# A change to a kernel

A Trainium2 kernel in raw Bass. Each change is traced through the code before it is run; then its result is given, and at the end why.

## The inputs

From the reference program:

~~~python
kernel_name = 'mk_decoder_postln_d1_seqx_r4_6172a6'
~~~

The reference program's inputs, by name, type and shape:

~~~text
x: float32 [1, 2048, 256]
ctx_1024: float32 [1, 1601, 256]
L0_attn_u: float32 [256, 16]
L0_attn_v: float32 [256, 16]
L0_attn_decay_logit: float32 [16]
L0_attn_alpha_logit: float32 [16]
L0_attn_k_base_gate_logit: float32 []
L0_attn_k_base_kernel: float32 [4]
L0_attn_proj_w: float32 [256, 256]
L0_attn_proj_b: float32 [256]
L0_attn_norm1_w: float32 [256]
L0_attn_norm2_w: float32 [256]
L0_attn_mlp_w1: float32 [256, 1024]
L0_attn_mlp_b1: float32 [1024]
L0_attn_mlp_w2: float32 [1024, 256]
L0_attn_mlp_b2: float32 [256]
L0_xattn_Wq: float32 [256, 256]
L0_xattn_Wk: float32 [256, 256]
L0_xattn_Wv: float32 [256, 256]
L0_xattn_gru_wi: float32 [768, 256]
L0_xattn_gru_wh: float32 [768, 256]
L0_xattn_gru_bi: float32 [768]
L0_xattn_gru_bh: float32 [768]
L0_xattn_slot_norm_w: float32 [256]
L0_xattn_input_norm_w: float32 [256]
L0_ffn_router_w: float32 [256, 8]
L0_ffn_router_b: float32 [8]
L0_ffn_expert_bias: float32 [8]
L0_ffn_w1: float32 [8, 256, 1024]
L0_ffn_b1: float32 [8, 1024]
L0_ffn_w2: float32 [8, 1024, 256]
L0_ffn_b2: float32 [8, 256]
~~~

## The kernel

This version passes the check below. Parts that the changes do not touch are left out, as marked.

~~~python
from contextlib import ExitStack
import concourse.bass as bass
from concourse import mybir
F32 = mybir.dt.float32
F32R = mybir.dt.float32r
I32 = mybir.dt.int32
ALU = mybir.AluOpType
ACT = mybir.ActivationFunctionType
AX_X = mybir.AxisListType.X
P = 128
T = 2048
D = 256
DH = D // P
NT = T // P
CH = 512
NC = T // CH
TPC = CH // P
R = 16
# ... lines 19 to 22 left out
FT = F // P
M = 1601
MT = -(-M // P)
MROWS = [min(P, M - m * P) for m in range(MT)]
ITERS = 3
NE = 8
# ... lines 29 to 31 left out
NEWTON = 3
RSQRT_STEPS = 2 + 3 * NEWTON
def bc(ap, axis, n):
    return ap.unsqueeze(axis).broadcast_to([*ap.shape[:axis], n, *ap.shape[axis:]])
class Chain:
    def __init__(self, eng, sem, base=0):
        self.eng, self.sem, self.n, self.base = eng, sem, 0, base
    def step(self, ins):
        self.n += 1
        ins.then_inc(self.sem, 1)
        self.eng.wait_ge(self.sem, self.base + self.n)
    def mark(self, ins):
        self.n += 1
        ins.then_inc(self.sem, 1)
        return self.base + self.n
# ... lines 47 to 50 left out
        chain.step(v.scalar_tensor_tensor(out=tmp, in0=y, scalar=-0.5, in1=y, op0=ALU.mult, op1=ALU.mult))
        chain.step(v.tensor_tensor(tmp, tmp, x, ALU.mult))
        chain.step(v.scalar_tensor_tensor(out=y, in0=tmp, scalar=1.5, in1=y, op0=ALU.add, op1=ALU.mult))
def three_pass(pe, out, w_hi, w_lo, x_hi, x_lo, start, stop):
    pe.matmul(out, w_hi, x_lo, start=start, stop=False)
    pe.matmul(out, w_lo, x_hi, start=False, stop=False)
    return pe.matmul(out, w_hi, x_hi, start=False, stop=stop)
def decay_attention_and_mlp(nc, io, shared):
    ident, ones, sT = shared["ident"], shared["ones"], shared["sT"]
    with ExitStack() as ctx:
        def sb(name, shape, dt=F32):
            return ctx.enter_context(nc.sbuf_tensor(name, shape, dt))
        def sem(name):
            return ctx.enter_context(nc.semaphore(name))
        bank = [ctx.enter_context(nc.psum_tensor(f"a_bank{i}", [P, CH], F32)) for i in range(8)]
# ... lines 66 to 104 left out
        S = sb("a_S", [P, 4, D])
# ... lines 106 to 115 left out
        vchain, achain, gchain = sem("a_vchain"), sem("a_achain"), sem("a_gchain")
        squares, zeroed, gammas, expos, coef_ok = (sem(f"a_{n}") for n in ("squares", "zeroed", "gammas", "expos", "coef_ok"))
# ... lines 118 to 126 left out
        def chunk(c):
            return slice(c * CH, (c + 1) * CH)
# ... lines 129 to 193 left out
        def _(act):
# ... lines 195 to 238 left out
            def high_part(c):
                for h in range(DH):
                    act.wait_ge(hT_mm, DH * c + h + 1)
                    act.activation(hT_hi[:, h, chunk(c % 3)], bank[2 + (c % 2) * 2 + h][:], ACT.Copy,
                                   scale=cols[:, 2 + h:3 + h]).then_inc(hT_hi_ok, 1)
# ... lines 244 to 251 left out
            for c in range(NC):
                for f in range(FT):
# ... lines 254 to 257 left out
                    act.activation(g32[:, f % 2], bank[6 + f % 2][:], ACT.Gelu_apprx_tanh,
                                   bias=cols[:, 4 + f:5 + f]).then_inc(gelu_ok, 1)
# ... lines 260 to 272 left out
        def _(v):
# ... lines 274 to 303 left out
            for g in range(2):
# ... lines 305 to 307 left out
                sq = qk_sq[:, ts].rearrange("p t a r -> p (t a) r")
# ... lines 309 to 391 left out
        def _(pe):
# ... lines 393 to 402 left out
            for t in range(NT + 2):
                if t == 0:
                    pe.wait_ge(cats, 2)
                if t < NT:
# ... lines 407 to 409 left out
                    pe.transpose(bank[t % 2][0:96, P:2 * P], kcat[:, t].rearrange("p s r -> p (s r)"),
                                 ident[:]).then_inc(turned, 1)
# ... lines 412 to 472 left out
            for c in range(NC):
# ... lines 474 to 489 left out
                for j in range(TPC):
# ... lines 491 to 493 left out
                    for f in range(FT):
                        pe.wait_ge(g_ok, c * FT + f + 1)
                        last = three_pass(pe, bank[t % 2][:, 0:D], g_hi[:, f, j * P:(j + 1) * P], g_lo[:, f, j * P:(j + 1) * P],
                                          w2_hi[:, f], w2_lo[:, f], f == 0, f == FT - 1)
                    last.then_inc(y_mm, 1)
            turn_x1(NC - 2)
            turn_x1(NC - 1)
def cross_attention(nc, io, shared):
# ... lines 502 to 508 stand in the diff
        def sem(name, stack=ctx):
            return stack.enter_context(nc.semaphore("x_" + name))
        psum = ctx.enter_context(nc.psum_tensor("x_psum", [P, 8, CH], F32))
        bank = [psum[:, i] for i in range(8)]
        w1 = shared["w1"] = nc.alloc_sbuf_tensor_at("w1", [P, NE, DH, F], F32, offset=-(-nc.sbuf_base // 32) * 32)
        kq_hi = sb("x_kq_hi", [P, DH, M], F32R)
        kq_lo = sb("x_kq_lo", [P, DH, M], F32R)
        v_hi = sb("x_v_hi", [P, MT, D], F32R)
        v_lo = sb("x_v_lo", [P, MT, D], F32R)
        E_beside = NE * DH * F // HALF - -(-2 * (DH * M + MT * D) // HALF)
        E_first = sb("x_E_first", [P, E_beside, HALF])
        sb("x_gap", [P, NE * DH * F - 2 * (DH * M + MT * D) - E_beside * HALF])
# ... lines 521 to 523 left out
        wh_lo = sb("x_wh_lo", [P, DH, G], F32R)
        rs16 = sb("x_rs16", [P, MT])
        bias = sb("x_bias", [P, 4 * DH])
        def hs(h):
            return slice(h * P, (h + 1) * P)
        def chunk(c):
# ... lines 530 to 546 stand in the diff
                if self.reused(c):
                    act.wait_ge(stat_mm, g - 1)
                act.activation(self.sq[c % 2], sT[:, :, chunk(c)], ACT.Square).then_inc(sq_ok, 1)
            def add_squares(self, pool, g, c):
                sq = self.sq[c % 2]
                pool.wait_ge(sq_ok, g + 1)
                pool.tensor_tensor(sq[:, 0], sq[:, 0], sq[:, 1], ALU.add).then_inc(sum_ok, 1)
            def square_sums(self, pe, g, c):
                pe.wait_ge(sum_ok, g + 1)
                if self.reused(c):
                    pe.wait_ge(diag_ok, g - 1)
                for j in range(TPC):
                    last = pe.matmul(bank[4 + c % 2][:, j:j + 1], self.sq[c % 2][:, 0, j * P:(j + 1) * P], ones[:, 0:1],
                                     start=True, stop=True)
                last.then_inc(stat_mm, 1)
            def rms(self, v, k, g, c):
                tiles = slice(c * TPC, (c + 1) * TPC)
                v.wait_ge(stat_mm, g + 1)
                k.step(v.tensor_scalar(st[:, 0, tiles], bank[4 + c % 2][:, 0:TPC], 1.0 / D, EPS_RMS, ALU.mult, ALU.add))
# ... lines 566 to 596 stand in the diff
        e = sb("x_e", [P, 2, HALF])
        p_hi = sb("x_p_hi", [P, 2, HALF], F32R)
        p_lo = sb("x_p_lo", [P, 2, HALF], F32R)
        acc = sb("x_acc", [P, T])
        rw = sb("x_rw", [P, NT])
        mx = sb("x_mx", [P, 2, NC + 2])
        inv = sb("x_inv", [P, MT, 3])
# ... lines 604 to 618 stand in the diff
        Q = 2 * MT
        def turn(q):
# ... lines 621 to 626 stand in the diff
            with act.Fori(0, ITERS) as it:
                def weights_hi(q):
                    half, m = turn(q)
                    n = MROWS[m]
                    src = e[0:n, m % 2] if half == 0 else E[m][0:n]
# ... lines 632 to 639 stand in the diff
                def updates_hi(c):
                    act.wait_ge(u_ok, it * NC + c + 1)
                    if c >= 2:
# ... lines 643 to 677 stand in the diff
                take_updates(3)
                updates_hi(0)
                for c in range(NC):
                    after = (it + 1) * NC + c - 1
                    if c + 1 < NC:
                        updates_hi(c + 1)
                    if c >= 1:
                        act.wait_ge(s_ok, it * GH + DH * c + 1)
                        norm.squares(act, after, c - 1)
                    for h in range(DH):
                        i = c * DH + h
                        r, z, arg, new = (gates[i % 2][:, j] for j in range(4))
                        act.wait_ge(r_mm, it * GH + i + 1)
# ... lines 691 to 698 stand in the diff
                        act.activation(new, arg, ACT.Tanh, bias=bias[:, 2 * DH + h:2 * DH + h + 1]).then_inc(n_ok, 1)
        @block.vector
# ... lines 701 to 715 stand in the diff
                    src = e[0:n, m % 2] if half == 0 else E[m][0:n]
                    v.wait_ge(p_hi_ok, it * Q + q + 1)
                    if q >= 2:
                        v.wait_ge(upd_mm, it * Q + q - 1)
# ... lines 720 to 775 stand in the diff
                    v.wait_ge(u_hi_ok, it * NC + c + 1)
                    v.tensor_tensor(u_lo[c % 2], U[c], u_hi[c % 2].bitcast(F32), ALU.subtract).then_inc(u_lo_ok, 1)
                updates_lo(0)
                norm_updates(2)
                norm_updates(3)
                for c in range(NC):
                    after = (it + 1) * NC + c - 1
                    if c + 1 < NC:
                        updates_lo(c + 1)
                    for h in range(DH):
                        i = c * DH + h
                        r, z, arg, new = (gates[i % 2][:, j] for j in range(4))
                        s = sT[:, h, chunk(c)]
                        v.wait_ge(hn_mm, it * GH + i + 1)
                        v.wait_ge(r_ok, it * GH + i + 1)
# ... lines 791 to 797 stand in the diff
                        v.wait_ge(in_mm, it * GH + i + 1)
                        v.tensor_tensor(arg, arg, bank[3], ALU.add).then_inc(arg_ok, 1)
                        v.wait_ge(n_ok, it * GH + i + 1)
# ... lines 801 to 814 stand in the diff
        def _(pool):
            with pool.Fori(0, ITERS) as it:
                norm.add_squares(pool, it * NC + NC - 1, NC - 1)
                for c in range(NC - 1):
                    norm.add_squares(pool, (it + 1) * NC + c, c)
        @block.tensor
        def _(pe):
            with pe.Fori(0, ITERS) as it:
                def update(q):
                    half, m = turn(q)
                    n = MROWS[m]
                    pe.wait_ge(p_lo_ok, it * Q + q + 1)
                    for c in range(2):
                        for h in range(DH):
                            b = (4 if half == 0 else 0) + DH * c + h
# ... lines 830 to 869 stand in the diff
                    updates = [(wi_hi, wi_lo, u_hi[c % 2][:, k], u_lo[c % 2][:, k], k) for k in range(DH)]
                    steps = slots * ("s" in parts) + updates * ("u" in parts)
                    for i, (w_hi, w_lo, x_hi, x_lo, k) in enumerate(steps):
                        if x_hi is updates[0][2]:
                            pe.wait_ge(u_lo_ok, it * NC + c + 1)
                        last = three_pass(pe, bank[b], w_hi[:, k, cols], w_lo[:, k, cols], x_hi, x_lo,
                                          i == 0, i == len(steps) - 1)
# ... lines 877 to 887 stand in the diff
                        if i > 0:
                            pe.wait_ge(r_ok, it * GH + i)
# ... lines 890 to 896 stand in the diff
                            norm.square_sums(pe, after, c - 1)
# ... lines 898 to 905 stand in the diff
    wi_hi, wi_lo, wh_hi, wh_lo, rs16, bias = (dest[n] for n in ("wi_hi", "wi_lo", "wh_hi", "wh_lo", "rs16", "bias"))
    G = 3 * D
    def sb(name, shape, dt=F32):
        return ctx.enter_context(nc.sbuf_tensor("y_" + name, shape, dt))
    def sem(name):
        return ctx.enter_context(nc.semaphore("y_" + name))
# ... lines 912 to 918 left out
    cols = sb("cols", [P, 2 * DH])
    bi = sb("bi", [P, 2 * 3 * DH])
    junk = sb("junk", [P, 2, D])
# ... lines 922 to 928 stand in the diff
    wkq_mm, wkq_ok, kq_mm, kq_hi_ok, kq_lo_ok = (sem(n) for n in ("wkq_mm", "wkq_ok", "kq_mm", "kq_hi_ok", "kq_lo_ok"))
    wi_mm, wi_hi_ok, wi_lo_ok, wh_hi_ok, wh_lo_ok = sem("wi_mm"), sem("wi_hi_ok"), sem("wi_lo_ok"), sem("wh_hi_ok"), sem("wh_lo_ok")
    FULL = MT - 1
    keys = [(h, c) for c in range(-(-M // CH)) for h in range(DH)]
    gru = [(h, n0, min(CH, G - n0)) for h in range(DH) for n0 in range(0, G, CH)]
    with nc.Block() as block:
        @block.sync
        def _(sp):
# ... lines 937 to 942 left out
            sp.dma_start(cx[0:MROWS[-1], FULL], io["ctx"][FULL * P:]).then_inc(ld_c, 16)
# ... lines 944 to 947 left out
        def _(pool):
            for c in range(FIRST):
                norm.add_squares(pool, c, c)
            pool.wait_ge(wh_hi_ok, 1)
            pool.tensor_tensor(wh_lo[:], whT[:], wh_hi[:].bitcast(F32), ALU.subtract).then_inc(wh_lo_ok, 1)
            pool.wait_ge(v_hi_ok, 2)
            pool.tensor_tensor(v_lo[:, VG[1]], v32[:, VG[1]], v_hi[:, VG[1]].bitcast(F32), ALU.subtract).then_inc(wh_lo_ok, 1)
            pool.wait_ge(wh_lo_ok, 2)
        @block.scalar
# ... lines 957 to 964 stand in the diff
                act.wait_ge(kq_mm, i + 1)
# ... lines 966 to 980 stand in the diff
            act.wait_ge(ld_g, 48)
            act.activation(wh_hi[:], whT[:], ACT.Copy).then_inc(wh_hi_ok, 1)
            act.wait_ge(v32_ok, MT)
            for g in range(2):
                act.activation(v_hi[:, VG[g]], v32[:, VG[g]], ACT.Copy).then_inc(v_hi_ok, 1)
            for i, (h, n0, n) in enumerate(gru):
                act.wait_ge(wi_mm, i + 1)
                act.activation(wi_hi[:, h, n0:n0 + n], bank[4 + i][:, 0:n], ACT.Copy,
                               scale=cols[:, h:h + 1]).then_inc(wi_hi_ok, 1)
        @block.vector
        def _(v):
            k = Chain(v, vchain)
            v.memset(cx[:, FULL], 0.0).then_inc(zeroed, 1)
            v.memset(st[:], 0.0).then_inc(s_ok, 1)
            v.wait_ge(s_ok, 1)
            norm.rms(v, k, 0, 0)
            norm.rms(v, k, 1, 1)
# ... lines 998 to 1001 left out
            def keys_lo(i):
                h, c = keys[i]
                n = min(CH, M - c * CH)
                v.wait_ge(kq_hi_ok, i + 1)
                v.scalar_tensor_tensor(out=kq_lo[:, h, c * CH:c * CH + n], in0=bank[KEY_BANKS[i % DEEP]][:, 0:n],
# ... lines 1007 to 1022 stand in the diff
            rsqrt_steps(v, k, rs[:], ss[:], tmp[:])
            for m in range(MT):
                v.tensor_scalar(v32[:, m], cx[:, m], rs[:, m:m + 1], None, ALU.mult).then_inc(v32_ok, 1)
            k.step(v.tensor_scalar(rs16[:], rs[:], float(D) ** -0.5, None, ALU.mult))
# ... lines 1027 to 1029 left out
            k.mark(v.tensor_tensor(v_lo[:, VG[0]], v32[:, VG[0]], v_hi[:, VG[0]].bitcast(F32), ALU.subtract))
            for i, (h, n0, n) in enumerate(gru):
                v.wait_ge(wi_hi_ok, i + 1)
                v.scalar_tensor_tensor(out=wi_lo[:, h, n0:n0 + n], in0=bank[4 + i][:, 0:n], scalar=cols[:, h:h + 1],
                                       in1=wi_hi[:, h, n0:n0 + n].bitcast(F32), op0=ALU.mult,
                                       op1=ALU.subtract).then_inc(wi_lo_ok, 1)
            k.mark(v.tensor_tensor(bias[:, 0:2 * DH], bi[:, 0:2 * DH], bi[:, 3 * DH:5 * DH], ALU.add))
            k.mark(v.tensor_copy(bias[:, 2 * DH:3 * DH], bi[:, 2 * DH:3 * DH]))
# ... lines 1038 to 1040 left out
        def _(pe):
# ... lines 1042 to 1048 left out
            norm.broadcast(pe, 0, 0)
            norm.square_sums(pe, 2, 2)
            pe.wait_ge(wkq_ok, DH)
            pe.wait_ge(ld_cT, 16)
            for i, (h, c) in enumerate(keys):
                if i == 1 or i == 3:
                    norm.broadcast(pe, (i + 1) // 2, (i + 1) // 2)
                n = min(CH, M - c * CH)
                if i >= DEEP:
                    pe.wait_ge(kq_lo_ok, i - DEEP + 1)
                for k in range(DH):
                    last = pe.matmul(bank[KEY_BANKS[i % DEEP]][:, 0:n], wkq[:, k, h * P:(h + 1) * P], cxT[:, k, c * CH:c * CH + n],
# ... lines 1061 to 1067 stand in the diff
                                     start=(k == 0), stop=(k == DH - 1))
                last.then_inc(wi_mm, 1)
SLOTS = 256
SH = SLOTS // P
TOP = 2
TILES = T * TOP // SLOTS + NE - 1
ROWS = TILES * SLOTS
PLACES = ROWS // P
assert PLACES <= P
SHIFT = SLOTS.bit_length() - 1
def layer_norm_factors(v, k, tiles, z, stats, mv, rs, tmp, nb, counted):
    sl = slice(tiles[0], tiles[-1] + 1)
    for t in tiles:
        mark = k.mark(v.bn_stats(stats[:, t], z[:, t]))
    v.wait_ge(k.sem, mark)
    for t in tiles:
        mark = k.mark(v.bn_aggr(mv[:, t], stats[:, t]))
    v.wait_ge(k.sem, mark)
    k.step(v.tensor_scalar(nb[:, sl], mv[:, sl, 1], EPS_LN, None, ALU.add))
    rsqrt_steps(v, k, rs[:, sl], nb[:, sl], tmp[:, sl])
    v.scalar_tensor_tensor(out=nb[:, sl], in0=mv[:, sl, 0], scalar=-1.0, in1=rs[:, sl], op0=ALU.mult,
                           op1=ALU.mult).then_inc(counted, 1)
def route(nc, io, shared):
    ident, ones, sT = shared["ident"], shared["ones"], shared["sT"]
    emap, token_of, row_of, gate = shared["emap"], shared["token_of"], shared["row_of"], shared["gate"]
    w2, b1, b2, ld_e = (shared[n] for n in ("w2", "b1", "b2", "ld_e"))
# ... lines 1094 to 1096 left out
    with ExitStack() as ctx:
        def sb(name, shape, dt=F32):
            return ctx.enter_context(nc.sbuf_tensor("r_" + name, shape, dt))
        def sem(name):
            return ctx.enter_context(nc.semaphore("r_" + name))
        bank = [ctx.enter_context(nc.psum_tensor(f"r_bank{i}", [P, CH], F32)) for i in range(8)]
# ... lines 1103 to 1107 left out
        rw = sb("rw", [P, DH, NE])
# ... lines 1109 to 1141 left out
        ld_r, consts, gchain, vchain = (sem(n) for n in ("ld_r", "consts", "gchain", "vchain"))
        turn_mm, z_ok, norm_ok, x2_ok, x2T_mm, x2T_ok, lg_mm, sub_ok, exp_ok = (
            sem(n) for n in ("turn_mm", "z_ok", "norm_ok", "x2_ok", "x2T_mm", "x2T_ok", "lg_mm", "sub_ok", "exp_ok"))
# ... lines 1145 to 1148 left out
        def _(sp):
# ... lines 1150 to 1153 left out
            sp.dma_start(rw[:], io["router_w"].rearrange("(c p) e -> p c e", p=P)).then_inc(ld_r, 16)
# ... lines 1155 to 1164 left out
        def _(pool):
# ... lines 1166 to 1181 left out
            for q in range(4):
                ks = quarter(q)
# ... lines 1184 to 1204 left out
        def _(v):
            k = Chain(v, vchain)
            for c in range(NC):
                tiles = list(range(c * TPC, (c + 1) * TPC))
# ... lines 1209 to 1269 left out
            for g in range(4):
                ks = quarter(g)
# ... lines 1272 to 1327 left out
def experts(nc, io, shared):
    ident, sT, emap = shared["ident"], shared["sT"], shared["emap"]
    token_of, row_of = shared["token_of"], shared["row_of"]
    w1, w2, b1, b2, ld_e = (shared[n] for n in ("w1", "w2", "b1", "b2", "ld_e"))
    FP = FT // 2
    with ExitStack() as ctx:
        def sb(name, shape, dt=F32):
            return ctx.enter_context(nc.sbuf_tensor("e_" + name, shape, dt))
        def sem(name):
            return ctx.enter_context(nc.semaphore("e_" + name))
        bank = [ctx.enter_context(nc.psum_tensor(f"e_bank{i}", [P, CH], F32)) for i in range(8)]
# ... lines 1339 to 1342 left out
        room = sT[:].rearrange("p c (a n) -> p (c a) n", n=CH)
# ... lines 1344 to 1410 left out
        def _(act):
# ... lines 1412 to 1418 left out
            def body(i, slot, n, first=False, last=False):
# ... lines 1420 to 1425 left out
                for f in range(FP):
# ... lines 1427 to 1429 left out
                    for a in range(2):
                        act.activation(g32[f % 2][:, a], bank[1 + f % 2][:, a * SLOTS:(a + 1) * SLOTS], ACT.Gelu,
                                       bias=b1[:, bass.ds(ex * FT + (2 * f + a), 1)]).then_inc(g32_ok, 1)
# ... lines 1433 to 1539 left out
def combine(nc, io, shared):
    gate, x2, yk, ld_back = shared["gate"], shared["rows_back"], shared["results_back"], shared["ld_back"]
    with ExitStack() as ctx:
        def sb(name, shape, dt=F32):
            return ctx.enter_context(nc.sbuf_tensor("c_" + name, shape, dt))
        def sem(name):
            return ctx.enter_context(nc.semaphore("c_" + name))
        stats, mv = sb("stats", [P, NT, 6]), sb("mv", [P, NT, 2])
        nb, rs, tmp = sb("nb", [P, NT]), sb("rs", [P, NT]), sb("tmp", [P, NT])
        vchain, gated, summed, norm_ok, out_ok, stored = (sem(n) for n in ("vchain", "gated", "summed", "norm_ok", "out_ok", "stored"))
        loaded, BEFORE = shared["loaded"], 16
        block = ctx.enter_context(nc.Block())
        def chunk(c):
            return slice(c * TPC, (c + 1) * TPC)
# ... lines 1554 to 1596 left out
def program(nc, io):
    with ExitStack() as ctx:
        def sb(name, shape, dt=F32):
            return ctx.enter_context(nc.sbuf_tensor(name, shape, dt))
        shared = {"ident": sb("ident", [P, P]), "ones": sb("ones", [P, P]), "sT": sb("sT", [P, DH, T])}
        shared["loaded"] = [ctx.enter_context(nc.semaphore(f"loaded{c}")) for c in range(NC)]
        decay_attention_and_mlp(nc, io, shared)
        shared |= {"ld_e": ctx.enter_context(nc.semaphore("ld_e"))}
# ... lines 1605 to 1650 left out
~~~

## The check

Each version is built for the chip and then run in the instruction-level simulator with its race detector on. The run must end, and the outputs must be finite and agree with the reference within bounds. A version can fail by a data race, a semaphore race, a deadlock, NaN or inf, wrong values, a read of memory that it has not written, or a refusal by the build. The simulator fills memory that was never written with NaN and refuses most reads of bytes that still belong to an earlier tile.

## Change 1, to the kernel above

~~~diff
--- before.py
+++ after.py
@@ -502,7 +502,7 @@
     ident, ones, sT = shared["ident"], shared["ones"], shared["sT"]
     HALF = T // 2
     G = 3 * D
-    V_STEPS, v_steps = NC * (1 + RSQRT_STEPS) + MT * (NC + 2) + 2 + NC * DH * 2, []
+    V_STEPS, v_steps = NC * (1 + RSQRT_STEPS) + MT + 2 + NC * DH * 2, []
     with ExitStack() as ctx:
         def sb(name, shape, dt=F32, stack=ctx):
             return stack.enter_context(nc.sbuf_tensor(name, shape, dt))
@@ -530,17 +530,23 @@
             return slice(c * CH, (c + 1) * CH)
         sn_hi = sb("x_sn_hi", [P, DH, T], F32R)
         sn_lo = sb("x_sn_lo", [P, DH, T], F32R)
-        diag = sb("x_diag", [P, 2, CH])
+        rsB = sb("x_rsB", [P, T])
         st = sb("x_st", [P, 3, NT])
-        (sq_ok, sum_ok, stat_mm, diag_ok, bc_mm, prod_ok, sn_hi_ok, sn_lo_ok, s_ok, vchain) = (
-            sem(n) for n in ("sq_ok", "sum_ok", "stat_mm", "diag_ok", "bc_mm", "prod_ok", "sn_hi_ok", "sn_lo_ok", "s_ok", "vchain"))
-        def factors(v, values, slot, counted, tiles):
+        (sq_ok, sum_ok, stat_mm, diag_ok, bc_mm, rsB_ok, s_hi_ok, s_lo_ok, s_ok, vchain) = (
+            sem(n) for n in ("sq_ok", "sum_ok", "stat_mm", "diag_ok", "bc_mm", "rsB_ok", "s_hi_ok", "s_lo_ok", "s_ok", "vchain"))
+        def factors(v, diag, values, slot, counted, tiles):
             for j, t in enumerate(tiles):
-                last = v.tensor_scalar(diag[:, slot, j * P:(j + 1) * P], ident[:], values[:, t:t + 1], None, ALU.mult)
+                last = v.tensor_scalar(diag[slot][:, j * P:(j + 1) * P], ident[:], values[:, t:t + 1], None, ALU.mult)
             last.then_inc(counted, 1)
+        def slots_hi(act, c):
+            act.activation(sn_hi[:, :, chunk(c)], sT[:, :, chunk(c)], ACT.Copy).then_inc(s_hi_ok, 1)
+        def slots_lo(v, g, c):
+            v.wait_ge(s_hi_ok, g + 1)
+            v.tensor_tensor(sn_lo[:, :, chunk(c)], sT[:, :, chunk(c)], sn_hi[:, :, chunk(c)].bitcast(F32),
+                            ALU.subtract).then_inc(s_lo_ok, 1)
         class SlotNorm:
-            def __init__(self, sq, u32, first=False):
-                self.sq, self.u32, self.first = sq, u32, first
+            def __init__(self, sq, diag, first=False):
+                self.sq, self.diag, self.first = sq, diag, first
             def reused(self, c):
                 return not (self.first and c < 2)
             def squares(self, act, g, c):
@@ -566,31 +572,22 @@
                 rsqrt_steps(v, k, st[:, 1, tiles], st[:, 0, tiles], st[:, 2, tiles])
                 if self.reused(c):
                     v.wait_ge(bc_mm, g - 1)
-                factors(v, st[:, 1], c % 2, diag_ok, range(c * TPC, (c + 1) * TPC))
+                factors(v, self.diag, st[:, 1], c % 2, diag_ok, range(c * TPC, (c + 1) * TPC))
             def broadcast(self, pe, g, c):
                 pe.wait_ge(diag_ok, g + 1)
                 if self.reused(c):
-                    pe.wait_ge(prod_ok, g - 1)
-                pe.matmul(bank[6 + c % 2], ones[:], diag[:, c % 2], start=True, stop=True).then_inc(bc_mm, 1)
-            def normed(self, v, g, c):
-                v.wait_ge(bc_mm, g + 1)
-                if self.reused(c):
-                    v.wait_ge(sn_hi_ok, g - 1)
-                    v.wait_ge(sn_lo_ok, g - 1)
-                v.tensor_tensor(self.u32[c % 2], sT[:, :, chunk(c)], bc(bank[6 + c % 2], 1, DH), ALU.mult).then_inc(prod_ok, 1)
-            def normed_hi(self, act, g, c):
-                act.wait_ge(prod_ok, g + 1)
-                act.activation(sn_hi[:, :, chunk(c)], self.u32[c % 2], ACT.Copy).then_inc(sn_hi_ok, 1)
-            def normed_lo(self, v, g, c):
-                v.wait_ge(sn_hi_ok, g + 1)
-                v.tensor_tensor(sn_lo[:, :, chunk(c)], self.u32[c % 2], sn_hi[:, :, chunk(c)].bitcast(F32),
-                                ALU.subtract).then_inc(sn_lo_ok, 1)
+                    pe.wait_ge(rsB_ok, g - 1)
+                pe.matmul(bank[6 + c % 2], ones[:], self.diag[c % 2], start=True, stop=True).then_inc(bc_mm, 1)
+            def keep(self, act, g, c):
+                act.wait_ge(bc_mm, g + 1)
+                act.activation(rsB[:, chunk(c)], bank[6 + c % 2], ACT.Copy).then_inc(rsB_ok, 1)
         with ExitStack() as pre:
             first_sq = sb("y_sq", [P, 2, DH, CH], stack=pre)
-            first_u32 = sb("y_u32", [P, 2, DH, CH], stack=pre)
-            first = SlotNorm([first_sq[:, i] for i in range(2)], [first_u32[:, i] for i in range(2)], first=True)
+            first_diag = sb("y_diag", [P, 2, CH], stack=pre)
+            first = SlotNorm([first_sq[:, i] for i in range(2)], [first_diag[:, i] for i in range(2)], first=True)
             dest = dict(kq_hi=kq_hi, kq_lo=kq_lo, v_hi=v_hi, v_lo=v_lo, wi_hi=wi_hi, wi_lo=wi_lo, wh_hi=wh_hi,
-                        wh_lo=wh_lo, rs16=rs16, bias=bias, norm=first, st=st, s_ok=s_ok, prod_ok=prod_ok, vchain=vchain)
+                        wh_lo=wh_lo, rs16=rs16, bias=bias, norm=first, st=st, s_ok=s_ok, rsB_ok=rsB_ok, vchain=vchain,
+                        slots_hi=slots_hi, slots_lo=slots_lo)
             prepare_context(nc, io, pre, bank, dest)
         E_rest = sb("x_E_rest", [P, MT - E_beside, HALF])
         E = [E_first[:, m] for m in range(E_beside)] + [E_rest[:, m] for m in range(MT - E_beside)]
@@ -604,15 +601,16 @@
         room = E_rest[:].rearrange("p m (a n) -> p (m a) n", n=CH)
         gates = [room[:, 4 + 4 * i:8 + 4 * i] for i in range(2)]
         sq = [room[:, 12 + DH * i:12 + DH * (i + 1)] for i in range(2)]
-        u32 = [room[:, 16 + DH * i:16 + DH * (i + 1)] for i in range(2)]
+        norm_diag = [room[:, 18 + i] for i in range(2)]
+        row_diag = [E_first[:, 0, chunk(i)] for i in range(2)]
         U = [e[:, c].rearrange("p (h n) -> p h n", h=DH) for c in range(2)] + [room[:, DH * c:DH * (c + 1)] for c in range(2)]
         u_hi = [p_hi[:, i].rearrange("p (h n) -> p h n", h=DH) for i in range(2)]
         u_lo = [p_lo[:, i].rearrange("p (h n) -> p h n", h=DH) for i in range(2)]
-        norm = SlotNorm(sq, u32)
-        (score_mm, neg_ok, exp_ok, inv_ok, p_hi_ok, p_lo_ok, acc_ok, upd_mm) = (
-            sem(n) for n in ("score_mm", "neg_ok", "exp_ok", "inv_ok", "p_hi_ok", "p_lo_ok", "acc_ok", "upd_mm"))
-        (U_ok, s_hi_ok, s_lo_ok, row_mm, rdiag_ok, rbc_mm, u_ok, u_hi_ok, u_lo_ok) = (
-            sem(n) for n in ("U_ok", "s_hi_ok", "s_lo_ok", "row_mm", "rdiag_ok", "rbc_mm", "u_ok", "u_hi_ok", "u_lo_ok"))
+        norm = SlotNorm(sq, norm_diag)
+        (score_mm, scaled, neg_ok, exp_ok, inv_ok, p_hi_ok, p_lo_ok, acc_ok, upd_mm) = (
+            sem(n) for n in ("score_mm", "scaled", "neg_ok", "exp_ok", "inv_ok", "p_hi_ok", "p_lo_ok", "acc_ok", "upd_mm"))
+        (U_ok, row_mm, rdiag_ok, rbc_mm, u_ok, u_hi_ok, u_lo_ok) = (
+            sem(n) for n in ("U_ok", "row_mm", "rdiag_ok", "rbc_mm", "u_ok", "u_hi_ok", "u_lo_ok"))
         (r_mm, z_mm, hn_mm, in_mm, r_ok, z_ok, hr_ok, arg_ok, n_ok) = (
             sem(n) for n in ("r_mm", "z_mm", "hn_mm", "in_mm", "r_ok", "z_ok", "hr_ok", "arg_ok", "n_ok"))
         GH = NC * DH
@@ -621,6 +619,13 @@
             if q < MT - 1:
                 return 0, q
             return {MT - 1: (1, 0), MT: (0, MT - 1)}.get(q, (1, q - MT))
+        LAST = NC - 1
+        opening = [(0, 0), (0, 1), (0, 2), (1, 0), (1, 1), (1, 2), (0, 3), (2, 0), (2, 1), (1, 3), (2, 2), (2, 3)]
+        multiplied = opening + [(m, c) for m in range(3, MT) for c in range(NC)]
+        taken = [(0, 0), (0, 1), (0, 2), (1, 0), (1, 1), (1, 2), (0, 3), (1, 3)] + [(m, c) for m in range(2, MT) for c in range(NC)]
+        score_no = {mc: i + 1 for i, mc in enumerate(multiplied)}
+        scaled_no = {mc: i + 1 for i, mc in enumerate(taken)}
+        SCORES = MT * NC
         block = ctx.enter_context(nc.Block())
         @block.scalar
         def _(act):
@@ -632,8 +637,6 @@
                     if q >= 2:
                         act.wait_ge(upd_mm, it * Q + q - 1)
                     act.activation(p_hi[0:n, q % 2], src, ACT.Copy, scale=inv[0:n, m, 2:3]).then_inc(p_hi_ok, 1)
-                def slots_hi(c):
-                    act.activation(sn_hi[:, :, chunk(c)], sT[:, :, chunk(c)], ACT.Copy).then_inc(s_hi_ok, 1)
                 def take_updates(c):
                     b = 4 + DH * c if c < 2 else DH * (c - 2)
                     act.activation(U[c], psum[:, b:b + DH], ACT.Copy).then_inc(U_ok, 1)
@@ -643,35 +646,28 @@
                         act.wait_ge(in_mm, it * GH + DH * (c - 1))
                     act.activation(u_hi[c % 2], U[c], ACT.Copy).then_inc(u_hi_ok, 1)
                 act.wait_ge(s_ok, it * GH + 1)
-                norm.squares(act, it * NC + NC - 1, NC - 1)
-                norm.normed_hi(act, it * NC + NC - 1, NC - 1)
+                norm.squares(act, it * NC + LAST, LAST)
+                slots_hi(act, LAST)
+                norm.keep(act, it * NC + LAST, LAST)
                 for m in range(MT):
                     n = MROWS[m]
+                    act.wait_ge(neg_ok, it * MT + m + 1)
+                    for half in range(2):
+                        scores = e[0:n, m % 2] if half == 0 else E[m][0:n]
+                        act.activation(scores, scores, ACT.Exp, bias=inv[0:n, m, 0:1],
+                                       accum_out=mx[0:n, m % 2, NC + half:NC + half + 1]).then_inc(exp_ok, 1)
                     if m == MT - 1:
                         weights_hi(MT - 1)
-                    act.wait_ge(neg_ok, it * MT + m + 1)
-                    if m == 0:
-                        act.wait_ge(sn_lo_ok, it * NC + NC)
-                    for half in range(2):
-                        if half == 0 and m >= 2:
-                            act.wait_ge(acc_ok, it * MT * NC + (m - 2) * NC + 2)
-                            act.wait_ge(p_lo_ok, it * Q + m - 1)
-                        out = e[0:n, m % 2] if half == 0 else E[m][0:n]
-                        act.activation(out, psum[0:n, 2 * half:2 * half + 2].rearrange("p a n -> p (a n)"), ACT.Exp,
-                                       bias=inv[0:n, m, 0:1], scale=rs16[0:n, m:m + 1],
-                                       accum_out=mx[0:n, m % 2, NC + half:NC + half + 1]).then_inc(exp_ok, 1)
                     act.wait_ge(inv_ok, it * MT + m + 1)
                     weights_hi(m if m < MT - 1 else MT)
                 for m in range(1, MT):
                     weights_hi(MT + m)
                     if m == 2:
                         act.wait_ge(upd_mm, it * Q + MT + 1)
-                        act.wait_ge(acc_ok, (it + 1) * MT * NC)
+                        act.wait_ge(acc_ok, (it + 1) * MT * 2)
                         act.wait_ge(p_lo_ok, it * Q + MT + 1)
                     if 2 <= m < 4:
                         take_updates(m - 2)
-                    elif 4 <= m < 4 + NC:
-                        slots_hi(m - 4)
                 act.wait_ge(upd_mm, (it + 1) * Q)
                 act.wait_ge(p_lo_ok, (it + 1) * Q)
                 take_updates(2)
@@ -691,8 +687,10 @@
                         if i >= 2:
                             act.wait_ge(s_ok, it * GH + i)
                         act.activation(r, bank[1], ACT.Sigmoid, bias=bias[:, h:h + 1]).then_inc(r_ok, 1)
+                        if c >= 1 and h == 0:
+                            slots_hi(act, c - 1)
                         if c >= 1 and h == 1:
-                            norm.normed_hi(act, after, c - 1)
+                            norm.keep(act, after, c - 1)
                         act.wait_ge(z_mm, it * GH + i + 1)
                         act.activation(z, bank[2], ACT.Sigmoid, bias=bias[:, DH + h:DH + h + 1]).then_inc(z_ok, 1)
                         act.wait_ge(arg_ok, it * GH + i + 1)
@@ -701,15 +699,17 @@
         def _(v):
             with v.Fori(0, ITERS) as it:
                 k = Chain(v, vchain, it * V_STEPS + dest["steps"])
-                def add_weights(m, c):
+                def add_weights(m):
                     n = MROWS[m]
-                    src = e[0:n, m % 2, chunk(c)] if c < 2 else E[m][0:n, chunk(c - 2)]
-                    if m == 0:
-                        v.tensor_scalar(acc[0:n, chunk(c)], src, inv[0:n, m, 2:3], None, ALU.mult).then_inc(acc_ok, 1)
-                    else:
-                        v.wait_ge(acc_ok, it * MT * NC + (m - 1) * NC + c + 1)
-                        v.scalar_tensor_tensor(out=acc[0:n, chunk(c)], in0=src, scalar=inv[0:n, m, 2:3],
-                                               in1=acc[0:n, chunk(c)], op0=ALU.mult, op1=ALU.add).then_inc(acc_ok, 1)
+                    for half in range(2):
+                        src = e[0:n, m % 2] if half == 0 else E[m][0:n]
+                        total = acc[0:n, half * HALF:(half + 1) * HALF]
+                        if m == 0:
+                            v.tensor_scalar(total, src, inv[0:n, m, 2:3], None, ALU.mult).then_inc(acc_ok, 1)
+                        else:
+                            v.wait_ge(acc_ok, it * MT * 2 + (m - 1) * 2 + half + 1)
+                            v.scalar_tensor_tensor(out=total, in0=src, scalar=inv[0:n, m, 2:3], in1=total,
+                                                   op0=ALU.mult, op1=ALU.add).then_inc(acc_ok, 1)
                 def weights_lo(q):
                     half, m = turn(q)
                     n = MROWS[m]
@@ -720,56 +720,67 @@
                     v.scalar_tensor_tensor(out=p_lo[0:n, q % 2], in0=src, scalar=inv[0:n, m, 2:3],
                                            in1=p_hi[0:n, q % 2].bitcast(F32), op0=ALU.mult,
                                            op1=ALU.subtract).then_inc(p_lo_ok, 1)
-                norm.rms(v, k, it * NC + NC - 1, NC - 1)
-                for m in range(MT):
+                def scale(m, c):
                     n = MROWS[m]
-                    for c in range(NC):
-                        if m == 0 and c == 1:
-                            norm.normed(v, it * NC + NC - 1, NC - 1)
-                        if m == 0 and c == 2:
-                            norm.normed_lo(v, it * NC + NC - 1, NC - 1)
-                        v.wait_ge(score_mm, it * MT * NC + m * NC + c + 1)
-                        mark = k.mark(v.tensor_reduce(mx[0:n, m % 2, c:c + 1], bank[c][0:n], AX_X, ALU.max))
-                        if c == 0 and m >= 1:
-                            weights_lo(m - 1)
-                        if c == 1 and m == MT - 1:
-                            weights_lo(MT - 1)
-                    v.wait_ge(vchain, mark)
-                    k.step(v.tensor_reduce(inv[0:n, m, 0:1], mx[0:n, m % 2, 0:NC], AX_X, ALU.max))
-                    v.tensor_scalar(inv[0:n, m, 0:1], inv[0:n, m, 0:1], rs16[0:n, m:m + 1], -1.0,
-                                    ALU.mult, ALU.mult).then_inc(neg_ok, 1)
-                    if m >= 1:
-                        for c in range(NC):
-                            add_weights(m - 1, c)
+                    out = e[0:n, m % 2, chunk(c)] if c < 2 else E[m][0:n, chunk(c - 2)]
+                    v.wait_ge(score_mm, it * SCORES + score_no[m, c])
+                    if c == LAST and m == 0:
+                        v.wait_ge(rsB_ok, it * NC + NC)
+                    v.tensor_tensor_reduce(out, bank[c][0:n], rsB[0:n, chunk(c)], rs16[0:n, m:m + 1], -3e38,
+                                           ALU.mult, ALU.max, mx[0:n, m % 2, c:c + 1]).then_inc(scaled, 1)
+                def negated_max(m):
+                    n = MROWS[m]
+                    v.wait_ge(scaled, it * SCORES + max(scaled_no[m, c] for c in range(NC)))
+                    v.tensor_reduce(inv[0:n, m, 0:1], mx[0:n, m % 2, 0:NC], AX_X, ALU.max, negate=True).then_inc(neg_ok, 1)
+                def inverse_sum(m):
+                    n = MROWS[m]
                     v.wait_ge(exp_ok, it * Q + 2 * m + 2)
                     k.step(v.tensor_tensor(inv[0:n, m, 1:2], mx[0:n, m % 2, NC:NC + 1], mx[0:n, m % 2, NC + 1:NC + 2], ALU.add))
                     v.reciprocal(inv[0:n, m, 2:3], inv[0:n, m, 1:2]).then_inc(inv_ok, 1)
+                    v.wait_ge(inv_ok, it * MT + m + 1)
+                scale(0, 0)
+                scale(0, 1)
+                slots_lo(v, it * NC + LAST, LAST)
+                scale(0, 2)
+                scale(1, 0)
+                norm.rms(v, k, it * NC + LAST, LAST)
+                scale(1, 1)
+                scale(1, 2)
+                scale(0, 3)
+                negated_max(0)
+                scale(1, 3)
+                inverse_sum(0)
+                negated_max(1)
+                weights_lo(0)
+                add_weights(0)
+                inverse_sum(1)
+                for m in range(2, MT):
+                    for c in range(NC):
+                        scale(m, c)
+                        if c == 0:
+                            weights_lo(m - 1)
+                    negated_max(m)
+                    add_weights(m - 1)
+                    inverse_sum(m)
+                weights_lo(MT - 1)
                 weights_lo(MT)
                 def norm_updates(c):
                     v.wait_ge(U_ok, it * NC + c + 1)
                     v.wait_ge(rbc_mm, it * NC + c + 1)
                     v.tensor_tensor(U[c], U[c], bc(bank[4 + c], 1, DH), ALU.mult).then_inc(u_ok, 1)
-                def slots_lo(c):
-                    v.wait_ge(s_hi_ok, it * NC + c + 1)
-                    v.tensor_tensor(sn_lo[:, :, chunk(c)], sT[:, :, chunk(c)], sn_hi[:, :, chunk(c)].bitcast(F32),
-                                    ALU.subtract).then_inc(s_lo_ok, 1)
                 for m in range(1, MT):
                     weights_lo(MT + m)
                     if m == 1:
-                        for c in range(NC):
-                            add_weights(MT - 1, c)
-                    if 4 <= m < 4 + NC:
-                        slots_lo(m - 4)
-                    if m == 7:
+                        add_weights(MT - 1)
+                    if m == 8:
                         v.wait_ge(row_mm, it + 1)
                         k.step(v.tensor_scalar(rw[:], bank[4][:, 0:NT], EPS_RMS, None, ALU.add))
                         k.step(v.reciprocal(rw[:], rw[:]))
-                        factors(v, rw, 0, rdiag_ok, range(0, TPC))
-                    if m in (8, 10, 11):
-                        c = {8: 1, 10: 2, 11: 3}[m]
+                    if 8 <= m < 8 + NC:
+                        c = m - 8
                         if c >= 2:
                             v.wait_ge(rbc_mm, it * NC + c - 1)
-                        factors(v, rw, c % 2, rdiag_ok, range(c * TPC, (c + 1) * TPC))
+                        factors(v, row_diag, rw, c % 2, rdiag_ok, range(c * TPC, (c + 1) * TPC))
                     if m in (11, 12):
                         norm_updates(m - 11)
                 def updates_lo(c):
@@ -791,7 +802,7 @@
                         v.scalar_tensor_tensor(out=arg, in0=bank[0], scalar=bias[:, 3 * DH + h:3 * DH + h + 1], in1=r,
                                                op0=ALU.add, op1=ALU.mult).then_inc(hr_ok, 1)
                         if c >= 1 and h == 1:
-                            norm.normed_lo(v, after, c - 1)
+                            slots_lo(v, after, c - 1)
                         if c >= 1 and h == 0:
                             norm.rms(v, k, after, c - 1)
                         v.wait_ge(hr_ok, it * GH + i + 1)
@@ -801,14 +812,12 @@
                         k.step(v.tensor_tensor(s, s, new, ALU.subtract))
                         k.step(v.tensor_tensor(s, s, z, ALU.mult))
                         v.tensor_tensor(s, s, new, ALU.add).then_inc(s_ok, 1)
-                        if c >= 1 and h == 0:
-                            norm.normed(v, after, c - 1)
                 v_steps.append(k.n)
         @block.sync
         def _(sp):
             sp.wait_ge(upd_mm, ITERS * Q)
             sp.wait_ge(p_lo_ok, ITERS * Q)
-            sp.wait_ge(acc_ok, ITERS * MT * NC)
+            sp.wait_ge(acc_ok, ITERS * MT * 2)
             for e in range(NE):
                 sp.dma_start(w1[:, e], io["w1"][e].rearrange("(c p) f -> p c f", p=P)).then_inc(shared["ld_e"], 16)
         @block.gpsimd
@@ -830,40 +839,44 @@
                             last = three_pass(pe, bank[b], v_hi[0:n, m, hs(h)], v_lo[0:n, m, hs(h)],
                                               p_hi[0:n, q % 2, chunk(c)], p_lo[0:n, q % 2, chunk(c)], m == 0, m == MT - 1)
                     last.then_inc(upd_mm, 1)
-                for m in range(MT):
+                def score(m, c):
                     n = MROWS[m]
                     ks = slice(m * P, m * P + n)
-                    for c in range(NC):
-                        if m == 0:
-                            if c == 1:
-                                norm.square_sums(pe, it * NC + NC - 1, NC - 1)
-                            if c == 2:
-                                norm.broadcast(pe, it * NC + NC - 1, NC - 1)
-                            pe.wait_ge(sn_lo_ok, it * NC + c + 1)
-                        elif c % 2 == 0:
-                            pe.wait_ge(exp_ok, it * Q + 2 * (m - 1) + c // 2 + 1)
-                        for h in range(DH):
-                            last = three_pass(pe, bank[c][0:n], kq_hi[:, h, ks], kq_lo[:, h, ks],
-                                              sn_hi[:, h, chunk(c)], sn_lo[:, h, chunk(c)], h == 0, h == DH - 1)
-                        last.then_inc(score_mm, 1)
-                    if m >= 1:
-                        update(m - 1)
-                pe.wait_ge(exp_ok, (it + 1) * Q)
+                    if m == 0:
+                        pe.wait_ge(s_lo_ok, it * NC + c + 1)
+                    else:
+                        pe.wait_ge(scaled, it * SCORES + scaled_no[m - 1, c])
+                    for h in range(DH):
+                        last = three_pass(pe, bank[c][0:n], kq_hi[:, h, ks], kq_lo[:, h, ks],
+                                          sn_hi[:, h, chunk(c)], sn_lo[:, h, chunk(c)], h == 0, h == DH - 1)
+                    last.then_inc(score_mm, 1)
+                for i, (m, c) in enumerate(multiplied):
+                    score(m, c)
+                    if (m, c) == (1, 1):
+                        norm.square_sums(pe, it * NC + LAST, LAST)
+                    if (m, c) == (0, 3):
+                        norm.broadcast(pe, it * NC + LAST, LAST)
+                    if c == LAST and m >= 2:
+                        update(m - 2)
+                update(MT - 2)
+                pe.wait_ge(scaled, (it + 1) * SCORES)
                 update(MT - 1)
                 update(MT)
                 def row_broadcast(c):
                     pe.wait_ge(rdiag_ok, it * NC + c + 1)
-                    pe.matmul(bank[4 + c], ones[:], diag[:, c % 2], start=True, stop=True).then_inc(rbc_mm, 1)
+                    pe.matmul(bank[4 + c], ones[:], row_diag[c % 2], start=True, stop=True).then_inc(rbc_mm, 1)
                 for m in range(1, MT):
                     update(MT + m)
-                    if m == 5:
-                        pe.wait_ge(acc_ok, (it + 1) * MT * NC)
+                    if m == 3:
+                        pe.wait_ge(acc_ok, (it + 1) * MT * 2)
                         pe.wait_ge(U_ok, it * NC + 2)
-                        for t in range(NT):
+                    if 3 <= m < 3 + NC:
+                        for t in range((m - 3) * TPC, (m - 2) * TPC):
                             last = pe.matmul(bank[4][:, t:t + 1], acc[:, t * P:(t + 1) * P], ones[:, 0:1], start=True, stop=True)
-                        last.then_inc(row_mm, 1)
-                    if m in (8, 9, 11, 12):
-                        row_broadcast((8, 9, 11, 12).index(m))
+                        if m == 2 + NC:
+                            last.then_inc(row_mm, 1)
+                    if m >= 9:
+                        row_broadcast(m - 9)
                 def gate(b, e_from, h, c, parts, counted):
                     cols = slice(e_from * D + h * P, e_from * D + (h + 1) * P)
                     slots = [(wh_hi, wh_lo, sn_hi[:, k, chunk(c)], sn_lo[:, k, chunk(c)], k) for k in range(DH)]
@@ -877,11 +890,10 @@
                     last.then_inc(counted, 1)
                 for c in range(NC):
                     after = (it + 1) * NC + c - 1
-                    pe.wait_ge(s_lo_ok, it * NC + c + 1)
                     for h in range(DH):
                         i = c * DH + h
                         if i == 0:
-                            pe.wait_ge(U_ok, (it + 1) * NC)
+                            pe.wait_ge(U_ok, it * NC + 3)
                         else:
                             pe.wait_ge(hr_ok, it * GH + i)
                         gate(0, 2, h, c, "s", hn_mm)
@@ -890,7 +902,9 @@
                         gate(1, 0, h, c, "su", r_mm)
                         if c >= 1 and h == 1:
                             norm.broadcast(pe, after, c - 1)
-                        if i > 0:
+                        if i == 0:
+                            pe.wait_ge(U_ok, (it + 1) * NC)
+                        else:
                             pe.wait_ge(z_ok, it * GH + i)
                         gate(2, 1, h, c, "su", z_mm)
                         if c >= 1 and h == 0:
@@ -898,8 +912,9 @@
                         if i > 0:
                             pe.wait_ge(arg_ok, it * GH + i)
                         gate(3, 2, h, c, "u", in_mm)
+                pe.wait_ge(hr_ok, (it + 1) * GH)
+                pe.wait_ge(r_ok, (it + 1) * GH)
                 pe.wait_ge(z_ok, (it + 1) * GH)
-                pe.wait_ge(arg_ok, (it + 1) * GH)
     assert v_steps == [V_STEPS], v_steps
 def prepare_context(nc, io, ctx, bank, dest):
     kq_hi, kq_lo, v_hi, v_lo = (dest[n] for n in ("kq_hi", "kq_lo", "v_hi", "v_lo"))
@@ -922,7 +937,8 @@
     ss, rs, tmp = sb("ss", [P, MT]), sb("rs", [P, MT]), sb("tmp", [P, MT])
     ld_w, ld_c, ld_cT, ld_g, zeroed = sem("ld_w"), sem("ld_c"), sem("ld_cT"), sem("ld_g"), sem("zeroed")
     squares, v32_ok, v_hi_ok = sem("squares"), sem("v32_ok"), sem("v_hi_ok")
-    norm, st, s_ok, prod_ok, vchain = (dest[n] for n in ("norm", "st", "s_ok", "prod_ok", "vchain"))
+    norm, st, s_ok, rsB_ok, vchain = (dest[n] for n in ("norm", "st", "s_ok", "rsB_ok", "vchain"))
+    slots_hi, slots_lo = dest["slots_hi"], dest["slots_lo"]
     FIRST = NC - 1
     KEY_BANKS, DEEP = (2, 3, 0, 1), 4
     VG = (slice(0, 8), slice(8, MT))
@@ -957,8 +973,10 @@
         def _(act):
             norm.squares(act, 0, 0)
             norm.squares(act, 1, 1)
-            norm.normed_hi(act, 0, 0)
+            slots_hi(act, 0)
             norm.squares(act, 2, 2)
+            slots_hi(act, 1)
+            slots_hi(act, 2)
             def keys_hi(i):
                 h, c = keys[i]
                 n = min(CH, M - c * CH)
@@ -966,15 +984,16 @@
                 act.activation(kq_hi[:, h, c * CH:c * CH + n], bank[KEY_BANKS[i % DEEP]][:, 0:n], ACT.Copy,
                                scale=cols[:, DH + h:DH + h + 1]).then_inc(kq_hi_ok, 1)
             keys_hi(0)
-            norm.normed_hi(act, 1, 1)
+            norm.keep(act, 0, 0)
             keys_hi(1)
+            norm.keep(act, 1, 1)
             act.wait_ge(ld_c, 32)
             for m in range(MT):
                 if m >= 2:
                     act.wait_ge(squares, m - 1)
                 act.activation(junk[:, m % 2], cx[:, m], ACT.Square, accum_out=ss[:, m:m + 1]).then_inc(squares, 1)
             keys_hi(2)
-            norm.normed_hi(act, 2, 2)
+            norm.keep(act, 2, 2)
             keys_hi(3)
             for i in range(4, len(keys)):
                 keys_hi(i)
@@ -1007,16 +1026,13 @@
                                        scalar=cols[:, DH + h:DH + h + 1],
                                        in1=kq_hi[:, h, c * CH:c * CH + n].bitcast(F32),
                                        op0=ALU.mult, op1=ALU.subtract).then_inc(kq_lo_ok, 1)
-            norm.normed(v, 0, 0)
-            norm.normed_lo(v, 0, 0)
+            slots_lo(v, 0, 0)
             norm.rms(v, k, 2, 2)
             keys_lo(0)
-            norm.normed(v, 1, 1)
-            norm.normed_lo(v, 1, 1)
+            slots_lo(v, 1, 1)
             keys_lo(1)
             keys_lo(2)
-            norm.normed(v, 2, 2)
-            norm.normed_lo(v, 2, 2)
+            slots_lo(v, 2, 2)
             keys_lo(3)
             v.wait_ge(squares, MT)
             k.step(v.tensor_scalar(ss[:], ss[:], 1.0 / D, EPS_RMS, ALU.mult, ALU.add))
@@ -1061,7 +1077,7 @@
                                      start=(k == 0), stop=(k == DH - 1))
                 last.then_inc(kq_mm, 1)
             pe.wait_ge(ld_g, 48)
-            pe.wait_ge(prod_ok, FIRST)
+            pe.wait_ge(rsB_ok, FIRST)
             for i, (h, n0, n) in enumerate(gru):
                 for k in range(DH):
                     last = pe.matmul(bank[4 + i][:, 0:n], wv[:, k, h * P:(h + 1) * P], wiT[:, k, n0:n0 + n],
~~~

### Trace

1. The diff in order.
- V_STEPS: `MT * (NC + 2)` becomes `MT`.
- `x_diag` goes and `x_rsB` [P, T] comes. `factors` takes its diag buffer. `slots_hi`/`slots_lo` split raw sT into `sn_hi`/`sn_lo`. `keep` copies bank 6/7 into rsB.
- Prep: `y_u32` becomes `y_diag`. Loop: `norm_diag` is room 18, 19, and `row_diag` is E[0].
- `opening`, `multiplied`, `taken`, `score_no` and `scaled_no` are new.
- ACT: Exp runs in place on SBUF, weights_hi(12) moves, and the acc_ok count is halved.
- DVE: `tensor_tensor_reduce` in `scale`, a new order, and row factors at m 8..11.
- PE: a new score order, update(m-2), spread row sums, and row broadcasts at m 9..12.
- GRU: slots_hi/lo and keep replace normed*. The U_ok waits are split and the tail waits change.
- Prep calls follow suit.

2. Is V_STEPS right? Per iteration, rms runs for LAST and for c-1 = 0, 1, 2, which gives NC*(1+RSQRT_STEPS). `inverse_sum` has one k.step for each of 13 m. `rw` has two, and the GRU keeps two per i. `scale` and `negated_max` use no chain. The sum equals the new formula, so the assert holds.

3. Do the numbering tables match issue order? DVE issues (0,0),(0,1),(0,2),(1,0),(1,1),(1,2),(0,3),(1,3), then m=2..12 by c, which is `taken`. PE iterates `multiplied`, so `score_no` holds by construction.

4. Can the opening deadlock? PE does scores (0,0..2) on s_lo_ok 1..3 from prep. (1,0) waits scaled 1, and (1,1) waits scaled 2, then square_sums waits sum_ok 4. ACT squares and pool feed that without PE. DVE does slots_lo(3) (ACT slots_hi follows squares), scale(0,2), scale(1,0), then rms on stat_mm 4, already reachable. PE (1,2) waits scaled 3, (0,3) waits s_lo_ok 4, and broadcast waits diag_ok 4, issued by that rms. ACT keep follows on bc_mm 4, and scale(0,3) takes rsB_ok 4. PE (2,0),(2,1) wait (1,0),(1,1). (1,3) waits scaled_no[0,3] = 7. No cycle appears.

5. Steady trip, m=5. score(5,c) waits scaled(4,c), then update(3) waits p_lo_ok 4, and weights_lo(3) ran after scale(4,0). weights_lo(4) after scale(5,0) waits p_hi_ok 5 and upd_mm 3, which is update(2) after score(4,3). ACT weights_hi(5) waits upd_mm 4, which is update(3). At the last m, weights_hi(12) needs upd_mm 11, update(10) after score(12,3). weights_hi(13) needs 12, update(11), whose p_lo_ok 12 came at scale(12,0). update(12) into banks 0..3 waits scaled 52. All reachable.

6. Does `scale(m,·)` overwrite live e[m%2]? Readers are weights_hi(m-2), weights_lo(m-2) and add_weights(m-2). weights_lo(m-2) waited on p_hi_ok, so ACT is finished, and the other two are earlier on DVE with semaphore waits between. ACT's in-place Exp waits neg_ok, and `negated_max` waited on the latest scaled of that m: 7 for m=0, 8 for m=1. weights_hi(m) reads the Exp result after inv_ok, which follows exp_ok. At m=12 the early weights_hi(12) is turn (1,0), reading E[0], finished long before.

7. Is rsB written before scale reads it? Only chunk 3 waits rsB_ok. In iteration 0, prep keeps chunks 0..2 and PE waits rsB_ok 3 within that block. Later, keep of chunk 2 sits on ACT at c=3, h=1, ahead of the tanh whose n_ok DVE waits for at i=7. The skill page on PSUM states that ScalarE's queue is strict FIFO, so n_ok stands behind keep. Chunk 3 for m ≥ 1 follows scale(0,3). Closed by `v.wait_ge(n_ok, it * GH + i + 1)`.

8. Aliases. Room index 19 fits, since the old u32 ended at 20. norm_diag is E[12]: scale(12,2) writes it after scale(0,3) waited on rsB_ok, so the broadcast has read it. In the GRU, rms writes it after weights_lo(25) waited for ACT's last read. row_diag on E[0] is written at m=8, after q=12 was consumed. The next scale(0,2) follows norm_updates(3), which waited on rbc_mm 4. In the GRU, sq at room 12..15 is written only after ACT waited p_lo_ok (it+1)*26.

9. PSUM. update(0) writes banks 4..7 after p_lo_ok 1, and weights_lo(0) stands behind rms (bank 5) and rsB_ok (bank 7). Row sums use bank 4 after U_ok 2, while updates accumulate in banks 0..3, so the start flags do not meet. row_mm increments at m=6, DVE reads at m=8, and row_broadcast(0) at m=9 waits rdiag_ok. DVE's rbc waits at m=10, 11 need PE's m=9, 10, whose weights_lo already ran.

10. GRU. gate 0 and gate 1 use banks 0, 1 after U_ok 3 (take_updates(2) read those). gate 2 waits U_ok 4. The dropped s_lo_ok wait: PE had waited s_lo_ok 4 at score(0,3). slots_hi(c-1) runs after r_mm of chunk c, so PE has left chunk c-1, and slots_lo follows it. At the tail the arg_ok wait on bank 3 goes, but score(0,3) waits on s_lo_ok from DVE, later than its read of bank 3. Banks 0..2 are covered by hr_ok, r_ok and z_ok.

11. Mathematics. (K·s)·rsB·rs16 equals the earlier normed score after scaling, and the negated max is the Exp bias. The GRU used raw sT before too, so one split serves both.

12. Prep. keep(0) follows keys_hi(0), and PE broadcast(0) precedes keys. broadcast(2) at i=3 waits rsB_ok 1. keys_hi(3) follows keep(2), whose bc_mm 3 comes before kq_mm 4. Banks 4..7 for wi wait rsB_ok 3. No cycle.

13. Legality and space. `tensor_tensor_reduce` takes one PSUM and one SBUF input, all starting at partition 0, with a per-partition rs16 pointer. VectorE allows one PSUM tensor input. The builder's argument order is not in the printed text. Space: rsB adds 8 KiB and x_diag returns 4 KiB, net +4 KiB in the loop phase. Left-out allocations prevent a full total. Prep nets zero.

14. Forecast: no fault was found. The riskiest new access is scale(0,0..2) reading rsB with no wait of its own, closed by the n_ok wait. What remains is the operand form of the new reduce, and the 4 KiB.

Verdict before the run: it passes the check (chance of passing: 77 in 100).

### Result

The version failed with a data race.

~~~text
RaceCondition: Single-core race (core 0)
WRITE(w1_2629) without proper synchronization with prior op READ(x_E_first) which is PE instruction #3428, but this WRITE is only synchronized with PE instructions through #3427. The current op is SDMA packets on HWDGE queue of SP (qSPDynamicHW) engines 0,1,2,3,4,5,6,7,8,9,10,11,12,13,14,15 (#23 on engine 0).
Prior Instruction I-5305 :  PE Matmult wait:S[x_rdiag_ok]>=R[PE_tmp_4447] out=[dt.float32@x_psum_set+3584:[[4096, 128], [1, 512]]] in=[dt.float32@x_E_first_set+512:[[3072, 128], [1, 512]], dt.float32@ones_set:[[128, 128], [1, 128]]] start_tensor_calc=True stop_tensor_calc=True tile_size=(128, 128) tile_position=(0, 0)  update:S[x_rbc_mm]++1
Current Instruction I-4358 :  SP DMACopy out=[dt.float32@w1_2629_set+12288:[[16384, 128], [1024, 2], [1, 1024]]] in=[dt.float32@in_w1_set+1572864:[[1024, 128], [131072, 2], [1, 1024]]] queue=qSPDynamicHW mode=Copy oob_is_err=True cce_op=AluOpType.bypass single_packet=False ant_dge_precooked=True  update:S[ld_e]+=16
~~~

## Trying a fix

The write is SP's load of `w1[:, 6]`: offset 12288 is 6 * 2048 floats. `w1` lies over the keys, the values and `x_E_first`, which starts at float 13060. The read is the `row_broadcast` matmul waiting on `x_rdiag_ok`; its +512 is `row_diag[1]`. SP waits for `upd_mm`, `p_lo_ok` and `acc_ok`. On PE the last `upd_mm` increment comes from `update(MT + 12)`, #3427, and `row_broadcast(3)` follows as #3428, after every count SP waits for. The line `row_diag = [E_first[:, 0, chunk(i)] for i in range(2)]` set this off: the old `x_diag` lay outside `w1`. SP has to wait for all `ITERS * NC` broadcasts on `rbc_mm`. This covers the `factors` writes too, since PE takes `rdiag_ok` first. Moving `row_diag` out would cost space or meet other aliases. Reuse inside the loop already waits on `rbc_mm`.

~~~diff
--- before.py
+++ after.py
@@ -819,4 +819,5 @@
             sp.wait_ge(p_lo_ok, ITERS * Q)
             sp.wait_ge(acc_ok, ITERS * MT * 2)
+            sp.wait_ge(rbc_mm, ITERS * NC)
             for e in range(NE):
                 sp.dma_start(w1[:, e], io["w1"][e].rearrange("(c p) f -> p c f", p=P)).then_inc(shared["ld_e"], 16)
~~~

`rbc_mm` rises once per `row_broadcast`, four per trip, so 12 is reached only when the last matmul has read `row_diag[1]`. PE, ACT and DVE never wait for these loads inside the block, so no cycle arises, and no space is added. The last trip was reached, so the build and two whole trips already hold. What remains is a fault behind this one, in the final GRU pass or the numerical comparison. Chance of passing: 90 in 100.

The patched version passed the check.

The run confirms that the wait removes the reported race; nothing was run on a chip. It cures the fault. All eight loads now wait for `rbc_mm`, though only e=6 overlaps `row_diag`, so the other seven wait for more than they need. "starts at float 13060" assumes unpadded tensors. "two whole trips already hold" was not shown for values, since these had not been compared.

## Why change 1 failed

A wait covers only what precedes the increment it counts. The message shows this, and the Trainium skill's overview page calls unsynchronised concurrent access to one memory a real hazard. Before the change the broadcast at m=12 also came after `update(MT + m)`, but it read `x_diag`, allocated outside `w1`. Nothing orders the pair on a chip either, yet the matmul is next on PE while e=6 is the seventh load, so actual corruption is unclear.

The trace in hindsight. Step 8 went wrong. For `row_diag` on E[0] it examined only the earlier users and "The next scale(0,2)", which exists only if another iteration follows. After the last iteration the next writer is SP: `sp.dma_start(w1[:, e], ...)`. No step visited that block; step 1's note that the acc_ok count is halved stands under ACT and speaks of ACT's wait.

The aliasing was readable in `E_beside = NE * DH * F // HALF - ...` and the `w1` allocation, and the three SP waits stand in the diff. Comparing them with the PE lines in the diff would have shown the gap.

To carry over. When a buffer is moved into scratch that a later load overlays, check that load's waits against the last reader and the last writer under the new name, including after the final loop iteration. A semaphore raised by an earlier matmul does not by itself cover a read issued behind it.
